# A change to a kernel

A Trainium2 kernel in raw Bass. Each change is traced through the code before it is run; then its result is given, and at the end why.

## The inputs

From the reference program:

~~~python
kernel_name = 'mk_adj_ffn_d1_adj_r2_e188a3'
~~~

The reference program's inputs, by name, type and shape:

~~~text
x: float32 [3327, 128]
adj: float32 [3327, 3327]
L0_gnn_gat_W: float32 [3, 128, 128]
L0_gnn_gat_a: float32 [3, 256, 1]
L0_gnn_edge_Wih: float32 [384, 128]
L0_gnn_edge_Whh: float32 [384, 128]
L0_gnn_edge_bih: float32 [384]
L0_gnn_edge_bhh: float32 [384]
L0_gnn_node_Wih: float32 [384, 128]
L0_gnn_node_Whh: float32 [384, 128]
L0_gnn_node_bih: float32 [384]
L0_gnn_node_bhh: float32 [384]
L0_ffn_gamma: float32 [128]
L0_ffn_beta: float32 [128]
L0_ffn_Wr: float32 [128, 8]
L0_ffn_br: float32 [8]
L0_ffn_W1: float32 [8, 128, 256]
L0_ffn_b1: float32 [8, 256]
L0_ffn_W2: float32 [8, 256, 128]
L0_ffn_b2: float32 [8, 128]
~~~

## The kernel

This version passes the check below. Parts that the changes do not touch are left out, as marked.

~~~python
from contextlib import ExitStack
import concourse.bass as bass
from concourse import mybir
import numpy as np
N = 3327
H = 128
HEADS = 3
TILES = -(-N // 128)
NP = TILES * 128
CHUNK = 512
CHUNKS = [(c, min(CHUNK, NP - c)) for c in range(0, NP, CHUNK)]
PARTS = ((0, 12), (12, TILES))
THIRDS = ((0, 8), (8, 16), (16, TILES))
SLOT = 8
ROWS = 3
SLOTS = 4
ALPHA = 0.2
NEG_INF = -9e15
LOWEST = -3e38
EPS = 1e-5
E = 8
HID = 256
HALVES = HID // 128
BLOCK = 416
BLOCKS = NP // BLOCK
SCORES = 2 * HEADS
STAT = 3
UW = 32
HE = H + SCORES + HEADS
GROWS = STAT * E
FREE = 2
def host_constants():
    ident = np.eye(128, dtype=np.float32)
# ... lines 34 to 44 left out
    iota = np.tile(np.arange(-E, 0, dtype=np.float32), (128, 1))
    return ident, sum_parts, pick_score, pick_expert, iota
class InOrder:
    def __init__(self, engine, semaphore):
        self.engine, self.semaphore, self.value = engine, semaphore, 0
    def done(self, instruction):
        instruction.then_inc(self.semaphore, 1)
        self.value = self.value + 1
        self.engine.wait_ge(self.semaphore, self.value)
GRU = {
# ... lines 55 to 59 left out
START = 10
def signalled(who, g, steps, back=0):
    each = GRU[who] if who == "settled" else len(GRU[who])
    return g * each + (START + steps - back * each)
def apart(engine, waits):
    engine.sem_inc(waits, 1)
def tiles_by_four(engine, first, end, body):
    rounds = (end - first) // SLOTS
    with engine.Fori(0, rounds) as p:
        for k in range(SLOTS):
            body(SLOTS * p + (first + k), k)
    for t in range(first + rounds * SLOTS, end):
        body(t, t % SLOTS)
class Steps:
    def __init__(self, engine, who, g, own=None):
        self.engine, self.who, self.g, self.own = engine, who, g, own
        self.signals, self.chain = [], 0
    def after(self, semaphore, who, name, back=0):
        self.engine.wait_ge(semaphore, signalled(who, self.g, GRU[who].index(name) + 1, back))
    def step(self, instruction, semaphore, name):
        self.signals.append(name)
        instruction.then_inc(semaphore, 1)
    def settled(self, instruction):
        self.chain += 1
        instruction.then_inc(self.own, 1)
        self.engine.wait_ge(self.own, signalled("settled", self.g, self.chain))
    def end(self):
        assert self.signals == GRU[self.who], self.signals
        assert self.own is None or self.chain == GRU["settled"], self.chain
def graph_layer_kernel(nc, x, x_t, adj_rows, adj_cols, diag, ident_in, sum_parts_in, pick_score_in,
# ... lines 90 to 93 left out
    ALU = mybir.AluOpType
    ACT = mybir.ActivationFunctionType
    AX = mybir.AxisListType
    ctx = ExitStack()
    with ctx:
        def sb(name, shape, dt=f32):
            return ctx.enter_context(nc.sbuf_tensor(name, shape, dt))
        def sem(name):
            return ctx.enter_context(nc.semaphore(name))
        psum = ctx.enter_context(nc.psum_tensor("psum", [128, 8 * 512], f32))
        bank = [psum[:, b * 512:(b + 1) * 512] for b in range(8)]
# ... lines 105 to 111 left out
        h_tile = sb("h_tile", [128, 2, HE])
        u_tile = sb("u_tile", [128, SLOTS, 2 * UW], bf16)
        node_w = sb("node_w", [128, 2, 3 * H])
        u_parts = sb("u_parts", [128, TILES, 2 * UW], bf16)
        ident = sb("ident", [128, 128])
# ... lines 117 to 136 left out
        NU = TILES * SCORES
# ... lines 138 to 145 left out
        masks = work[:, 0:SLOTS * CHUNK].bitcast(bf16).rearrange("p (b m c) -> p b m c", b=SLOTS, m=2)
# ... lines 147 to 150 left out
        RING = 2 * SLOT + 2
# ... lines 152 to 156 left out
        def carve(buffer, widths):
            views, at = [], 0
            for width in widths:
                views.append(buffer[:, at:at + width])
                at += width
            assert at <= buffer.shape[-1], (at, buffer.shape)
            return views
        (x_feat, xn, w1_f, w2_f) = carve(
            big[:, 0:RING * CHUNK + 2 * HEADS * CHUNK], [NP, NP, E * HID, E * HID])
# ... lines 166 to 175 left out
        (gw_f, bias_in_f, bias_f, gamma_sb, beta_sb, wr_sb, br_bc, b1_f, b2_sb, iota) = carve(
            u_parts[:, :, :].rearrange("p t c -> p (t c)").bitcast(f32),
            [HEADS * H, 12, 6, 1, 1, E, E, E * HALVES, H, E])
# ... lines 179 to 183 left out
        x_nm = heads[:, 2, :].rearrange("p (t f) -> p t f", f=H)
        RW = TILES * E
        (logit, rest, hot1, hot2, spare_f, gate, gbf_f, gparts_f, small_f) = (
            v for v in carve(work[:, 0:4096], [RW] * 6 + [RW // 2, STAT * RW, 6 * TILES]))
        logit, rest, hot1, hot2, picked, gate = (
            v.rearrange("p (t e) -> p t e", e=E) for v in (logit, rest, hot1, hot2, spare_f, gate))
        gbf = gbf_f.bitcast(bf16).rearrange("p (t e) -> p t e", e=E)
        gparts = gparts_f.rearrange("p (t q e) -> p t q e", q=STAT, e=E)
        first, second, where, gap, w_first, w_second = (small_f[:, k * TILES:(k + 1) * TILES] for k in range(6))
        act_f = work[:, 4096:4096 + 4 * BLOCK]
        act_h = act_f.rearrange("p (b a n) -> p b a n", b=2, a=HALVES)
        prod_h = heads[:, 0, 0:4 * BLOCK].rearrange("p (b a n) -> p b a n", b=2, a=HALVES)
        y_sb = heads[:, 1, 0:2 * BLOCK].rearrange("p (b n) -> p b n", b=2)
        x_in, small_in, gatw_in, consts = sem("x_in"), sem("small_in"), sem("gatw_in"), sem("consts")
        dve_order, pool_order = sem("dve_order"), sem("pool_order")
        h_ready, ht_psum, ht_ready = sem("h_ready"), sem("ht_psum"), sem("ht_ready")
        var_ready, root_ready = sem("var_ready"), sem("root_ready")
        v_psum, v_ready, u_clear, u_psum, u_ready = (sem(n) for n in (
            "v_psum", "v_ready", "u_clear", "u_psum", "u_ready"))
        a_in = [sem("a_in0"), sem("a_in1")]
        a_clear, a_tile, a_mask, a_used, a_sums, a_kept = (sem(f"a_{n}") for n in (
            "clear", "tile", "mask", "used", "sums", "kept"))
        s_psum, s_scaled, s_ready, s_stored = sem("s_psum"), sem("s_scaled"), sem("s_ready"), sem("s_stored")
        b_psum, b_ready, c_psum, c_ready, f_ready = (sem("b_psum"), sem("b_ready"), sem("c_psum"),
                                                     sem("c_ready"), sem("f_ready"))
        PATHS = ("plain", "signed")
        r_in = [sem(f"r_in{i}") for i in range(ROWS)]
        r_in_signed, r_free_signed = sem("r_in_signed"), sem("r_free_signed")
        r_max, r_exp, r_order = ({v: sem(f"{n}_{v}") for v in PATHS} for n in ("r_max", "r_exp", "r_order"))
        q_ready = sem("q_ready")
        h_in = [sem(f"h_in{i}") for i in range(3)]
        h_clear, h_copied, h_used, h_sums, h_kept = (sem(f"h_{n}") for n in (
            "clear", "copied", "used", "sums", "kept"))
        rows_done = sem("rows_done")
        k_ready, k_psum, k_rows, k_stored = (sem(f"k_{n}") for n in ("ready", "psum", "rows", "stored"))
        k_in = [sem("k_in0"), sem("k_in1")]
        d_stored, d_in = sem("d_stored"), sem("d_in")
        g_in = [sem(f"g_in{i}") for i in range(3)]
        g_y, g_e, g_w, g_mm, g_sums, g_kept = (sem("g_y"), sem("g_e"), sem("g_w"), sem("g_mm"),
                                               sem("g_sums"), sem("g_kept"))
        g_clear, g_relu, g_order_dve, g_tile = (sem(f"g_{n}") for n in ("clear", "relu", "order_dve", "tile"))
        early_in, pick_in, late_in, t_ready = sem("early_in"), sem("pick_in"), sem("late_in"), sem("t_ready")
        dense_in = sem("dense_in")
        by_pe, by_act, by_dve, dense_order = sem("by_pe"), sem("by_act"), sem("by_dve"), sem("dense_order")
        n_turned, n_normed, n_back, n_input = (sem(f"n_{n}") for n in ("turned", "normed", "back", "input"))
        l_psum, l_gap, l_weights, l_parts, l_turned, l_gates, l_rows = (
            sem(f"l_{n}") for n in ("psum", "gap", "weights", "parts", "turned", "gates", "rows"))
        m_hid, m_gate, m_act, m_prod, m_used, m_y, m_out = (
            sem(f"m_{n}") for n in ("hid", "gate", "act", "prod", "used", "y", "out"))
        m_stored = [sem("m_stored0"), sem("m_stored1")]
        dve_waits, pool_waits = sem("dve_waits"), sem("pool_waits")
        NCH = len(CHUNKS)
        EARLY_LOADS = 16
        parities = range(2)
        GROUPS = [(q, range(4 * q, min(4 * q + 4, TILES))) for q in range(-(-TILES // 4))]
        def stretches(c):
            for third, (t0, t1) in enumerate(THIRDS):
                yield t0, t0 + SLOT, (3 * c + third) % 2 * SLOT
            yield THIRDS[2][0] + SLOT, TILES, 2 * SLOT
        block = ctx.enter_context(nc.Block())
        @block.sync
        def _(sp):
# ... lines 246 to 250 left out
            for i in range(HEADS):
                sp.dma_start(att_vec[:, i, :], gat_a[i].rearrange("(s p) o -> p (s o)", p=128),
                             allow_slow_non_contiguous=True).then_inc(gatw_in, 16)
            for c, (c0, w) in enumerate(CHUNKS):
                for part, (t0, t1) in enumerate(PARTS):
                    if c > 0:
                        sp.wait_ge(a_used, TILES * (c - 1) + t1 + SLOTS)
                    src = adj_cols[t0 * 128:t1 * 128, c0:c0 + w].rearrange("(t p) c -> p t c", p=128)
                    sp.dma_start(cols[:, t0:t1, 0:w], src).then_inc(a_in[part], 16)
            def load_third(c, third, to, used, credit, loaded):
                c0, w = CHUNKS[c]
                t0, t1 = THIRDS[third]
                n = 3 * c + third
                if n >= 2:
                    sp.wait_ge(used, TILES * ((n - 2) // 3) + THIRDS[(n - 2) % 3][1] + credit)
                for a, b, at in ((t0, t0 + SLOT, n % 2 * SLOT), (t0 + SLOT, t1, 2 * SLOT)):
                    if a < b:
                        sp.dma_start(to[:, at:at + b - a, 0:w], adj_cols[a * 128:b * 128, c0:c0 + w]
                                     .rearrange("(t p) c -> p t c", p=128)).then_inc(loaded[third], 16)
            sp.wait_ge(a_used, TILES * NCH + SLOTS)
            for t in range(2):
                sp.dma_start(row[t], adj_rows[t * 128:(t + 1) * 128, :]).then_inc(r_in[t], 16)
# ... lines 273 to 313 left out
            for dst, src in early:
                sp.dma_start(dst, src, allow_slow_non_contiguous=True).then_inc(early_in, 16)
            sp.wait_ge(rows_done, 1)
            sp.dma_start(wih_e, edge_wih_t).then_inc(early_in, 16)
            sp.dma_start(whh_e, edge_whh_t).then_inc(early_in, 16)
            def to_all(k, i0, out, first, end):
                return sp.dma_start(out[:, :, first:end],
                                    stats_dram[i0:i0 + HEADS, first:end].partition_broadcast(128)).then_inc(k, 16)
# ... lines 322 to 324 left out
            for c, (c0, w) in enumerate(CHUNKS):
                for third, (t0, t1) in enumerate(THIRDS):
# ... lines 327 to 338 left out
                    load_third(c, third, ring, g_w, SLOTS, g_in)
            sp.wait_ge(g_w, TILES * NCH + SLOTS)
            for dst, src in ((x_feat, x_t), (diag_bc, diag.partition_broadcast(128))):
                sp.dma_start(dst, src).then_inc(late_in, 16)
            sp.wait_ge(g_mm, TILES * NCH + FREE)
            sp.dma_start(pick32[0:32, :, :], pick_expert_in).then_inc(pick_in, 16)
            sp.dma_start(w1_sb, w1.rearrange("e d f -> d e f")).then_inc(dense_in, 16)
            sp.dma_start(w2_sb, w2.rearrange("e (a p) d -> p e a d", p=128)).then_inc(dense_in, 16)
            with sp.Fori(0, BLOCKS // 2) as g:
                for b in parities:
                    sp.wait_ge(m_out, 2 * g + b + 1 + FREE)
                    sp.dma_start(out_t[:, bass.ds((2 * g + b) * BLOCK, BLOCK)], y_sb[:, b, :])\
                        .then_inc(m_stored[b], 16)
# ... lines 352 to 354 left out
        def _(pool):
# ... lines 356 to 358 left out
            nc.gpsimd.affine_select(out=off_diag[:, :], in_=off_diag[:, :], compare_op=ALU.not_equal,
                                    fill=0.0, base=0, pattern=[[-1, 128]], channel_multiplier=1)\
                .then_inc(consts, 1)
            def clear_diagonal(c, t, tile):
                c0, w = CHUNKS[c]
                if c0 <= t * 128 < c0 + w:
                    crossed = tile[:, t * 128 - c0:t * 128 - c0 + 128]
                    order.done(nc.gpsimd.affine_select(
                        out=crossed, in_=crossed, compare_op=ALU.not_equal, fill=0.0, base=0,
                        pattern=[[-1, 128]], channel_multiplier=1))
            pool.wait_ge(u_ready, 1)
            for c, (c0, w) in enumerate(CHUNKS):
                for part, (t0, t1) in enumerate(PARTS):
                    pool.wait_ge(a_in[part], 16 * (c + 1))
                    for t in range(t0, t1):
                        clear_diagonal(c, t, cols[:, t, :])
                    nc.gpsimd.nop().then_inc(a_clear, 1)
                    def copy_vectors(t, k):
                        n = TILES * c
                        pool.wait_ge(a_used, t + (n + 1))
                        nc.gpsimd.tensor_copy(u_tile[:, (n + k) % SLOTS, :],
                                              u_parts[:, bass.ds(t, 1), :].squeeze(1)).then_inc(a_tile, 1)
                    tiles_by_four(pool, t0, t1, copy_vectors)
            def feed(to, loaded, cleared, used, copied):
                for c in range(NCH):
                    for third, (t0, t1) in enumerate(THIRDS):
                        at = (3 * c + third) % 2 * SLOT
                        pool.wait_ge(loaded[third], (32 if third == 2 else 16) * (c + 1))
                        for t in range(t0, t1):
                            clear_diagonal(c, t, to[:, at + t - t0 if t < t0 + SLOT else SLOT + t - t0, :])
                        nc.gpsimd.nop().then_inc(cleared, 1)
                        with pool.Fori(0, (t1 - t0) // 2) as p:
                            for b in parities:
                                t = 2 * p + (t0 + b)
                                pool.wait_ge(used, TILES * c + 1 + t)
                                nc.gpsimd.tensor_copy(h_tile[:, b, 0:H], h[:, bass.ds(t, 1), 0:H].squeeze(1))\
                                    .then_inc(copied, 1)
            pool.wait_ge(h_ready, len(GROUPS))
            feed(ring_h, h_in, h_clear, h_used, h_copied)
            pool.wait_ge(h_used, TILES * NCH + FREE)
            feed(ring, g_in, g_clear, g_mm, g_tile)
        @block.scalar
        def _(act):
            def root(k):
                act.wait_ge(var_ready, k + 1)
                nc.scalar.activation(stats[:, 1, :], stats[:, 0, :], ACT.Sqrt).then_inc(root_ready, 1)
            root(0)
            for q in range(-(-TILES // 4)):
                n = min(4, TILES - 4 * q) * 128
                act.wait_ge(ht_psum, q + 1)
                nc.scalar.activation(h_t[:, q * 512:q * 512 + n], bank[q % 2][:, 0:n], ACT.Copy)\
                    .then_inc(ht_ready, 1)
            for c in range(NCH + 1):
                if c < NCH:
                    c0, w = CHUNKS[c]
                    act.wait_ge(a_sums, c + 1)
                    nc.scalar.activation(score_parts[:, c0:c0 + w], bank[c % 2][0:32, 0:w], ACT.Copy)\
                        .then_inc(a_kept, 1)
                    act.wait_ge(s_psum, c + 1)
                    if c >= 2:
                        act.wait_ge(s_ready, c - 1)
                    nc.scalar.activation(scaled[:, c % 2, 0:w], bank[2 + c % 2][0:32, 0:w], ACT.Copy,
                                         scale=ALPHA).then_inc(s_scaled, 1)
                if c >= 1:
                    c0, w = CHUNKS[c - 1]
                    for i in range(HEADS):
                        q = HEADS * (c - 1) + i
                        act.wait_ge(b_psum, q + 1)
# ... lines 427 to 430 left out
            def denominators_plain():
                nc.scalar.nop().then_inc(r_exp["plain"], HEADS + 1)
                with act.Fori(0, TILES // 2) as p:
                    for b in parities:
# ... lines 435 to 443 left out
            def denominators_signed():
                nc.scalar.nop().then_inc(r_exp["signed"], FREE)
                for head in range(HEADS):
                    with act.Fori(0, TILES // 2) as p:
                        for b in parities:
                            act.wait_ge(r_max["signed"], 2 * p + (TILES * head + b + 1))
                            nc.scalar.activation(masked[b], masked[b], ACT.Exp,
                                                 bias=neg_max[:, head, bass.ds(2 * p + b, 1)],
                                                 accum_out=denom[:, head, bass.ds(2 * p + b, 1)])\
                                .then_inc(r_exp["signed"], 1)
                act.wait_ge(r_exp["signed"], HEADS * TILES + FREE)
            with act.If(signed > 0):
                denominators_signed()
            with act.Else():
                denominators_plain()
            nc.scalar.nop().then_inc(rows_done, 1)
            act.wait_ge(k_psum, 1)
            nc.scalar.activation(by_row[:, 0, :], bank[7][0:HEADS * TILES, 0:128], ACT.Copy, scale=-1.0)\
# ... lines 462 to 468 left out
            LAST = HEADS - 1
            def exponentials(v):
                for c, (c0, w) in enumerate(CHUNKS):
                    if v == "signed":
                        with act.Fori(0, TILES) as t:
                            act.wait_ge(g_y, t + (TILES * c + 1))
                            place = wexp[:, 0:2, :, 0:w].rearrange("p b i c -> p (b i) c")
                            nc.scalar.activation(place, place, ACT.Exp, scale=-1.0).then_inc(g_e, 1)
                        continue
                    def tile(t, k):
                        n = TILES * c
                        slot = (n + k) % SLOTS
                        place = wexp[:, slot, LAST, 0:w]
                        act.wait_ge(g_w, t + (n + 1))
                        nc.scalar.activation(place, rowbuf[:, LAST, c0:c0 + w], ACT.Relu,
                                             bias=h[:, bass.ds(t, 1), H + SCORES + LAST]).then_inc(g_relu, 1)
                        act.wait_ge(g_y, t + (n + 1))
                        both = wexp[:, slot, 0:LAST, 0:w]
                        nc.scalar.activation(both, both, ACT.Exp, scale=-1.0)
                        act.wait_ge(g_relu, t + (n + 1))
                        nc.scalar.activation(place, place, ACT.Exp, scale=-1.0).then_inc(g_e, 1)
                    if c < 2:
                        act.wait_ge(k_in[c], 16)
# ... lines 492 to 543 left out
        def _(dve):
# ... lines 545 to 562 left out
                def inverse_root():
                    nc.vector.tensor_scalar(value, variance, EPS, None, ALU.add).then_inc(var_ready, 1)
                    roots.append(1)
                    dve.wait_ge(root_ready, len(roots))
                    order.done(nc.vector.reciprocal(inv, inv))
                    order.done(nc.vector.tensor_tensor(spare, inv, inv, ALU.mult))
                    order.done(nc.vector.tensor_tensor(spare, spare, value, ALU.mult))
                    order.done(nc.vector.tensor_scalar(spare, spare, -0.5, 1.5, ALU.mult, ALU.add))
                    order.done(nc.vector.tensor_tensor(inv, inv, spare, ALU.mult))
# ... lines 572 to 605 left out
                    def make_masks(t, k):
                        n = TILES * c
                        place = (n + k) % SLOTS
                        dve.wait_ge(a_used, t + (n + 1))
                        tile = cols[:, bass.ds(t, 1), 0:w].squeeze(1)
                        nc.vector.tensor_scalar(masks[:, place, 0, 0:w], tile, 0.0, None, ALU.is_gt)
                        nc.vector.tensor_scalar(masks[:, place, 1, 0:w], tile, 0.0, None, ALU.is_lt)\
                            .then_inc(a_mask, 1)
# ... lines 614 to 632 left out
            def maxima_plain():
                step = r_order["plain"]
                nc.vector.nop().then_inc(r_max["plain"], ROWS * HEADS)
                EACH = 6
                def clear_row(p, j):
                    b, turn = j % ROWS, j // ROWS
                    dve.wait_ge(r_in[b], 32 * p + 16 * (turn + 1))
                    crossed = row[b][:, bass.ds((EACH * p + j) * 128, 128)]
                    nc.vector.tensor_tensor(crossed, crossed, off_diag[:, :], ALU.mult).then_inc(step, 1)
                def mask_row(p, j):
                    b = j % ROWS
                    dve.wait_ge(step, 2 * EACH * p + (2 * j + 1))
                    nc.vector.tensor_scalar(row[b], row[b], 0.0, -NEG_INF, ALU.is_le, ALU.mult).then_inc(step, 1)
                def take(p, j, last=False):
                    ahead = (p, j + 1) if j < EACH - 1 else (p + 1, 0)
                    dve.wait_ge(step, 2 * EACH * p + (2 * j + 2))
# ... lines 649 to 667 left out
            def maxima_signed():
                step = r_order["signed"]
                nc.vector.nop().then_inc(r_free_signed, 1)
                EACH = 7
                for head in range(HEADS):
# ... lines 673 to 705 left out
                                                    row_max[:, 2:3], -1.0, None, ALU.mult)\
                                .then_inc(r_max["signed"], 1)
            with dve.If(signed > 0):
                maxima_signed()
                dve.wait_ge(r_max["signed"], HEADS * TILES)
            with dve.Else():
                maxima_plain()
            dve.wait_ge(rows_done, 1)
            order.done(nc.vector.tensor_scalar(inv_denom[:, :, :], denom[:, :, :], float(HEADS), None, ALU.mult))
            nc.vector.reciprocal(inv_denom[:, :, :], inv_denom[:, :, :]).then_inc(k_ready, 1)
            def keep(c):
                c0, w = CHUNKS[c]
                dve.wait_ge(g_sums, c + 1)
                if c == 0:
                    dve.wait_ge(d_in, 16)
                for i in range(HEADS):
                    nc.vector.tensor_tensor(heads[:, i, c0:c0 + w], heads[:, i, c0:c0 + w],
                                            bank[3 * (c % 2) + i][:, 0:w], ALU.mult).then_inc(g_kept, 1)
            def products_signed():
                nc.vector.nop().then_inc(g_w, SLOTS)
                for c, (c0, w) in enumerate(CHUNKS):
                    if c < 2:
                        dve.wait_ge(k_in[c], 16)
                    for first, end, at in stretches(c):
                        dve.wait_ge(g_clear, 3 * c + min(first // SLOT, 2) + 1)
                        with dve.Fori(0, end - first) as p:
                            n, t = TILES * c + first, p + first
                            for s in parities:
                                for i in range(HEADS):
                                    last = nc.vector.tensor_scalar(
                                        wexp[:, s, i, 0:w], rowbuf[:, i, c0:c0 + w],
                                        h[:, bass.ds(t, 1), H + HEADS * s + i], 0.0, ALU.subtract, ALU.max)
                            last.then_inc(g_y, 1)
                            dve.wait_ge(g_e, p + (n + 1))
                            dve.wait_ge(g_mm, p + (n + 2))
                            for s, part in enumerate((ALU.max, ALU.min)):
                                for i in range(HEADS):
# ... lines 743 to 747 left out
                            nc.vector.tensor_tensor(wadj[:, 0, :, 0:w], wadj[:, 0, :, 0:w],
                                                    wadj[:, 1, :, 0:w], ALU.add).then_inc(g_w, 1)
                    keep(c)
            def products_plain():
                nc.vector.nop().then_inc(g_w, SLOTS)
                def distance(c, t, k):
                    c0, w = CHUNKS[c]
                    n = TILES * c
                    dve.wait_ge(g_w, t + (n + 1))
                    for i in range(HEADS - 1):
                        last = nc.vector.tensor_scalar(wexp[:, (n + k) % SLOTS, i, 0:w], rowbuf[:, i, c0:c0 + w],
                                                       h[:, bass.ds(t, 1), H + i], 0.0, ALU.subtract, ALU.max)
                    last.then_inc(g_y, 1)
                def product(c, t, k, place):
                    c0, w = CHUNKS[c]
                    n = TILES * c
                    dve.wait_ge(g_e, t + (n + 1))
                    dve.wait_ge(g_mm, t + (n + 1))
                    nc.vector.tensor_tensor(wadj[:, k % 2, :, 0:w], wexp[:, (n + k) % SLOTS, :, 0:w],
                                            ring[:, bass.ds(place, 1), 0:w].broadcast_to([128, HEADS, w]),
                                            ALU.mult).then_inc(g_w, 1)
                dve.wait_ge(k_in[0], 16)
                distance(0, 0, 0)
                for c in range(NCH):
                    for first, end, at in stretches(c):
                        dve.wait_ge(g_clear, 3 * c + min(first // SLOT, 2) + 1)
                        if end - first < SLOTS:
                            for t in range(first, end):
# ... lines 776 to 793 left out
            for c in range(2):
                nc.vector.tensor_tensor(bias[:, c, :], bias_in[:, 2 * c, :], bias_in[:, 2 * c + 1, :], ALU.add)\
                    .then_inc(t_ready, 1)
            nc.vector.nop().then_inc(by_dve, START)
            nc.vector.nop().then_inc(dense_order, START)
            with dve.Fori(0, BLOCKS // 2) as gg:
                for b in parities:
# ... lines 801 to 803 left out
                    def candidate(gru, reset, bank_in, bank_hn, name):
                        at.settled(nc.vector.scalar_tensor_tensor(
                            out=reset, in0=bank_hn[:, 0:BLOCK], scalar=bias_in[:, 2 * gru + 1, 2:3], in1=reset,
                            op0=ALU.add, op1=ALU.mult))
                        at.step(nc.vector.scalar_tensor_tensor(
                            out=reset, in0=bank_in[:, 0:BLOCK], scalar=bias_in[:, 2 * gru, 2:3], in1=reset,
                            op0=ALU.add, op1=ALU.add), by_dve, name + " candidate")
                    def mix(out, update, cand, name):
                        at.after(by_act, "act", name + " tanh")
                        at.settled(nc.vector.tensor_tensor(out, h_t[:, here], cand, ALU.subtract))
                        at.settled(nc.vector.tensor_tensor(out, out, update, ALU.mult))
                        at.settled(nc.vector.tensor_tensor(out, out, cand, ALU.add))
# ... lines 816 to 832 left out
            def spread_out(value):
                return value.unsqueeze(2).broadcast_to(wide)
            def largest(values, best, hot):
                order.done(nc.vector.tensor_reduce(best, values, AX.X, ALU.max))
                order.done(nc.vector.tensor_tensor(picked, values, spread_out(best), ALU.is_equal))
                order.done(nc.vector.tensor_tensor(picked, picked, codes, ALU.mult))
                order.done(nc.vector.tensor_reduce(where, picked, AX.X, ALU.min))
                order.done(nc.vector.tensor_tensor(hot, codes, spread_out(where), ALU.is_equal))
# ... lines 841 to 846 left out
            largest(rest, second, hot2)
            nc.vector.tensor_tensor(gap, first, second, ALU.subtract).then_inc(l_gap, 1)
            dve.wait_ge(l_weights, 1)
            nc.vector.tensor_tensor(hot1, hot1, spread_out(w_first), ALU.mult)
            order.done(nc.vector.tensor_tensor(hot2, hot2, spread_out(w_second), ALU.mult))
            order.done(nc.vector.tensor_tensor(gate, hot1, hot2, ALU.add))
            for q in range(STAT):
                order.done(nc.vector.tensor_copy(gbf, gate))
                order.done(nc.vector.tensor_copy(gparts[:, :, q, :], gbf))
                if q < STAT - 1:
                    order.done(nc.vector.tensor_tensor(gate, gate, gparts[:, :, q, :], ALU.subtract))
            nc.vector.nop().then_inc(l_parts, 1)
            for q, tiles in GROUPS:
                w = len(tiles) * 128
                dve.wait_ge(l_gates, q + 1)
                nc.vector.tensor_copy(gates_t[0:GROWS, q * 512:q * 512 + w],
                                      gates_bf[0:GROWS, q * 512:q * 512 + w]).then_inc(l_rows, 1)
            nc.vector.nop().then_inc(m_prod, FREE)
            nc.vector.nop().then_inc(m_out, FREE)
            for b in parities:
                nc.vector.nop().then_inc(m_stored[b], 16)
            with dve.Fori(0, BLOCKS // 2) as gg:
                for gb in parities:
                    for e in range(E):
                        b, n = e % 2, E * gb + e
                        dve.wait_ge(m_act, 2 * E * gg + (n + 1))
                        dve.wait_ge(m_gate, 2 * E * gg + (n + 1))
                        dve.wait_ge(m_used, 2 * E * gg + (n + 1))
                        nc.vector.tensor_tensor(
                            prod_h[:, b, :, :], act_h[:, b, :, :],
                            bank[4 + b][:, 0:BLOCK].unsqueeze(1).broadcast_to([128, HALVES, BLOCK]), ALU.mult)\
                            .then_inc(m_prod, 1)
                    dve.wait_ge(m_y, 2 * gg + (gb + 1))
                    dve.wait_ge(m_stored[gb], 16 * gg + 16)
                    nc.vector.tensor_tensor(y_sb[:, gb, :], bank[6 + gb][:, 0:BLOCK],
                                            x_feat[:, bass.ds((2 * gg + gb) * BLOCK, BLOCK)], ALU.add)\
                        .then_inc(m_out, 1)
        @block.tensor
        def _(pe):
            pe.wait_ge(small_in, 48)
            pe.wait_ge(consts, 2)
            pe.wait_ge(gatw_in, 16 * (1 + HEADS))
            for i in range(HEADS):
                last = nc.tensor.matmul(bank[2][:, 2 * i:2 * i + 2], gat_wt_sb[:, i, :], att_vec[:, i, :],
                                        start=True, stop=True)
# ... lines 892 to 908 left out
            last.then_inc(u_psum, 1)
            def clear(out, free=None):
                m = out.shape[0]
                return nc.tensor.matmul(out, zero_bf[:, 0:m], zero_bf[:, 0:out.shape[1]], start=True, stop=False)
            def close(out):
                m = out.shape[0]
                return nc.tensor.matmul(out, zero_bf[:, 0:m], zero_bf[:, 0:out.shape[1]], start=False, stop=True)
            pe.wait_ge(u_ready, 1)
            for c in range(NCH + 2):
                if 1 <= c <= NCH:
                    c0, w = CHUNKS[c - 1]
                    pe.wait_ge(a_kept, c)
                    if c >= 3:
                        pe.wait_ge(s_ready, c - 2)
                    nc.tensor.matmul(bank[2 + (c - 1) % 2][0:32, 0:w], sum_parts[:, :],
                                     score_parts[:, c0:c0 + w], start=True, stop=True).then_inc(s_psum, 1)
                if c >= 2:
                    c0, w = CHUNKS[c - 2]
                    pe.wait_ge(s_ready, c - 1)
                    for i in range(HEADS):
                        q = HEADS * (c - 2) + i
                        if q >= 2:
                            pe.wait_ge(b_ready, q - 1)
                        nc.tensor.matmul(bank[4 + q % 2][:, 0:w], pick_score[:, i, :], scores[:, c0:c0 + w],
                                         start=True, stop=True).then_inc(b_psum, 1)
                    for t in range(c0 // 128, (c0 + w) // 128):
                        last = nc.tensor.matmul(bank[6][:, t * SCORES:(t + 1) * SCORES],
                                                scores[:, t * 128:(t + 1) * 128], ident[0:32, 0:SCORES],
                                                start=True, stop=True)
                    last.then_inc(c_psum, 1)
                if c < NCH:
                    w = CHUNKS[c][1]
                    parts = bank[c % 2][0:32, 0:w]
                    last = clear(parts)
                    if c == 0:
                        last.then_inc(a_used, SLOTS)
                    def add_up(t, k):
                        n = TILES * c
                        place = (n + k) % SLOTS
                        pe.wait_ge(a_tile, t + (n + 1))
                        pe.wait_ge(a_mask, t + (n + 1))
                        nc.tensor.matmul(parts, u_tile[:, place, 0:UW], masks[:, place, 0, 0:w], start=False,
                                         stop=False)
                        nc.tensor.matmul(parts, u_tile[:, place, UW:2 * UW], masks[:, place, 1, 0:w], start=False,
                                         stop=False).then_inc(a_used, 1)
                    tiles_by_four(pe, 0, TILES, add_up)
                    close(parts).then_inc(a_sums, 1)
            pe.wait_ge(f_ready, 1)
            signed = pe.value_load(flag[0:1, 0:1])
            pe.wait_ge(c_ready, 1)
            pe.wait_ge(b_ready, HEADS * NCH)
            for c, (c0, w) in enumerate(CHUNKS):
                last = clear(bank[c][:, 0:w])
                if c == 0:
                    last.then_inc(h_used, FREE)
                for first, end, at in stretches(c):
                    with pe.Fori(0, (end - first) // 2) as p:
                        for b in parities:
                            pe.wait_ge(h_copied, 2 * p + (TILES * c + first + b + 1))
                            nc.tensor.matmul(bank[c][:, 0:w], h_tile[:, b, 0:H],
                                             ring_h[:, bass.ds(2 * p + (at + b), 1), 0:w].squeeze(1), start=False,
                                             stop=False).then_inc(h_used, 1)
                last = close(bank[c][:, 0:w])
            last.then_inc(h_sums, 1)
            pe.wait_ge(rows_done, 1)
            nc.tensor.transpose(bank[7][0:HEADS * TILES, 0:128], neg_max[:, :, :].rearrange("p i t -> p (i t)"),
                                ident[:, :]).then_inc(k_psum, 1)
            pe.wait_ge(h_kept, NCH)
            pe.wait_ge(k_ready, 1)
            nc.tensor.transpose(bank[7][0:HEADS * TILES, 128:256], inv_denom[:, :, :].rearrange("p i t -> p (i t)"),
                                ident[:, :]).then_inc(k_psum, 1)
            def sum_heads(v):
                for c, (c0, w) in enumerate(CHUNKS):
                    if c >= 2:
                        pe.wait_ge(g_kept, HEADS * (c - 1))
                    sums = [bank[3 * (c % 2) + i][:, 0:w] for i in range(HEADS)]
                    for out in sums:
                        last = clear(out)
                    if c == 0:
                        last.then_inc(g_mm, FREE)
                    with pe.Fori(0, TILES // 2) as p:
                        for b in parities:
                            pe.wait_ge(g_tile, 2 * p + (TILES * c + b + 1))
                            pe.wait_ge(g_w, 2 * p + (TILES * c + b + 1 + SLOTS))
                            for i in range(HEADS):
                                last = nc.tensor.matmul(sums[i], h_tile[:, b, 0:H],
                                                        wadj[:, b if v == "plain" else 0, i, 0:w],
                                                        start=False, stop=False)
                            last.then_inc(g_mm, 1)
                    for out in sums:
                        last = close(out)
                    last.then_inc(g_sums, 1)
            with pe.If(signed > 0):
                sum_heads("signed")
            with pe.Else():
                sum_heads("plain")
            nc.tensor.nop().then_inc(by_pe, START)
            pe.wait_ge(g_kept, HEADS * NCH)
            pe.wait_ge(early_in, 16 * (EARLY_LOADS + 2))
            with pe.Fori(0, BLOCKS // 2) as gg:
                for b in parities:
                    here = bass.ds((2 * gg + b) * BLOCK, BLOCK)
                    at = Steps(pe, "pe", 2 * gg + b)
                    attention = gru_tmp[:, b, 0, :]
                    def both(out, gru, a, inp):
                        wih, whh = gru_w[gru]
                        nc.tensor.matmul(out[:, 0:BLOCK], wih[:, a * H:(a + 1) * H], inp, start=True, stop=False)
                        return nc.tensor.matmul(out[:, 0:BLOCK], whh[:, a * H:(a + 1) * H], h_t[:, here],
                                                start=False, stop=True)
                    def single(out, w, inp):
                        return nc.tensor.matmul(out[:, 0:BLOCK], w[:, 2 * H:3 * H], inp, start=True, stop=True)
# ... lines 1020 to 1031 left out
                    at.after(by_act, "act", "node gates", back=1)
                    at.after(by_act, "act", "attention")
                    both(bank[5], 1, 0, attention)
                    both(bank[6], 1, 1, attention)
                    at.step(single(bank[7], wih_n, attention), by_pe, "node")
                    at.end()
            pe.wait_ge(by_dve, signalled("dve", BLOCKS, 0))
            for q, tiles in GROUPS:
                for t in tiles:
                    last = nc.tensor.transpose(bank[q][:, (t - tiles[0]) * 128:(t - tiles[0] + 1) * 128],
                                               x_feat[:, t * 128:(t + 1) * 128], ident[:, :])
                last.then_inc(n_turned, 1)
            for q, tiles in GROUPS:
                pe.wait_ge(n_normed, q + 1)
                for t in tiles:
                    last = nc.tensor.transpose(bank[q][:, (t - tiles[0]) * 128:(t - tiles[0] + 1) * 128],
                                               x_nm[:, t, :], ident[:, :])
                last.then_inc(n_back, 1)
            for q, tiles in GROUPS:
                pe.wait_ge(n_input, q + 1)
                for t in tiles:
                    last = nc.tensor.matmul(bank[7][:, t * E:(t + 1) * E], xn[:, t * 128:(t + 1) * 128], wr_sb,
                                            start=True, stop=True)
            last.then_inc(l_psum, 1)
            pe.wait_ge(l_parts, 1)
            for q, tiles in GROUPS:
                for t in tiles:
                    last = nc.tensor.transpose(bank[q][0:GROWS, (t - tiles[0]) * 128:(t - tiles[0] + 1) * 128],
                                               gparts[:, t].rearrange("p q e -> p (q e)"), ident[:, :])
                last.then_inc(l_turned, 1)
            pe.wait_ge(l_rows, len(GROUPS))
            pe.wait_ge(dense_in, 32)
            nc.tensor.nop().then_inc(m_used, FREE)
            with pe.Fori(0, BLOCKS // 2) as gg:
                for gb in parities:
                    here = bass.ds((2 * gg + gb) * BLOCK, BLOCK)
                    y = bank[6 + gb][:, 0:BLOCK]
                    pe.wait_ge(m_out, 2 * gg + (gb + 1))
                    nc.tensor.matmul(y, b2_sb[0:GROWS, :], gates_t[0:GROWS, here], start=True, stop=False)
                    def down(e):
                        pe.wait_ge(m_prod, 2 * E * gg + (E * gb + e + 1 + FREE))
                        for a in range(HALVES):
                            last = nc.tensor.matmul(y, w2_sb[:, e, a, :], prod_h[:, e % 2, a, :], start=False,
                                                    stop=False)
                        last.then_inc(m_used, 1)
                        return last
                    for e in range(E):
                        b, n = e % 2, E * gb + e
                        pe.wait_ge(m_prod, 2 * E * gg + (n + 1))
                        for a in range(HALVES):
                            last = nc.tensor.matmul(bank[2 * b + a][:, 0:BLOCK],
                                                    w1_sb[:, e, a * 128:(a + 1) * 128], xn[:, here],
                                                    start=True, stop=True)
                        last.then_inc(m_hid, 1)
                        nc.tensor.matmul(bank[4 + b][:, 0:BLOCK], pick_bf[0:GROWS, e, :], gates_bf[0:GROWS, here],
                                         start=True, stop=True).then_inc(m_gate, 1)
                        if e >= 1:
                            down(e - 1)
                    down(E - 1)
                    close(y).then_inc(m_y, 1)
def kernel(**inputs):
    import concourse.bacc as bacc
    from concourse.bass_utils import run_bass_kernel_spmd
    def arr(name):
        return np.ascontiguousarray(inputs[name])
    x, adj = arr("x"), arr("adj")
    x_pad = np.zeros((NP, H), x.dtype)
    x_pad[:N] = x
    rows = np.zeros((NP, NP), adj.dtype)
    rows[:N, :N] = adj
    ident, sum_parts, pick_score, pick_expert, iota = host_constants()
    data = [("x", x_pad), ("x_t", x_pad.T), ("adj_rows", rows), ("adj_cols", rows.T), ("diag", rows.diagonal()),
            ("ident", ident), ("sum_parts", sum_parts), ("pick_score", pick_score),
            ("pick_expert", pick_expert), ("iota", iota), ("gat_w", arr("L0_gnn_gat_W")),
            ("gat_w_t", arr("L0_gnn_gat_W").transpose(0, 2, 1)), ("gat_a", arr("L0_gnn_gat_a")),
            ("edge_wih_t", arr("L0_gnn_edge_Wih").T), ("edge_whh_t", arr("L0_gnn_edge_Whh").T),
            ("edge_bih", arr("L0_gnn_edge_bih")), ("edge_bhh", arr("L0_gnn_edge_bhh")),
            ("node_wih_t", arr("L0_gnn_node_Wih").T), ("node_whh_t", arr("L0_gnn_node_Whh").T),
            ("node_bih", arr("L0_gnn_node_bih")), ("node_bhh", arr("L0_gnn_node_bhh")),
            ("gamma", arr("L0_ffn_gamma")), ("beta", arr("L0_ffn_beta")), ("wr", arr("L0_ffn_Wr")),
            ("br", arr("L0_ffn_br")), ("w1", arr("L0_ffn_W1")), ("b1", arr("L0_ffn_b1")),
            ("w2", arr("L0_ffn_W2")), ("b2", arr("L0_ffn_b2"))]
    nc = bacc.Bacc("TRN2", target_bir_lowering=False, num_devices=1)
    arrays, args = {}, []
    for name, a in data:
        a = np.ascontiguousarray(a)
        arrays[f"{name}_dram"] = a
        args.append(nc.dram_tensor(f"{name}_dram", a.shape, mybir.dt.from_np(a.dtype),
                                   kind="ExternalInput").ap())
    out = nc.dram_tensor("out_dram", (H, NP), mybir.dt.float32, kind="ExternalOutput").ap()
    scratch = [nc.dram_tensor(name, (SCORES, NP), mybir.dt.float32, kind="Internal").ap()
               for name in ("scores_dram", "stats_dram")]
    graph_layer_kernel(nc, *args, out, *scratch)
    result = run_bass_kernel_spmd(nc, [arrays], core_ids=[0])
    return np.ascontiguousarray(result.results[0]["out_dram"][:, :N].T)
~~~

## The check

Each version is built for the chip and then run in the instruction-level simulator with its race detector on. The run must end, and the outputs must be finite and agree with the reference within bounds. A version can fail by a data race, a semaphore race, a deadlock, NaN or inf, wrong values, a read of memory that it has not written, or a refusal by the build. The simulator fills memory that was never written with NaN and refuses most reads of bytes that still belong to an earlier tile. The race detector takes semaphore waits and drains, with what follows from them, as order. Queue order serves between TensorE's matmuls and transposes, except in the row-tile case below; on another engine it does not order a compute instruction's write after an earlier compute instruction's read, whatever the distance. It also counts as data races, when nothing orders them, two engines on one PSUM bank and 32-partition quadrant, reads included; two matmuls from different row tiles of one tiling mode into one bank and quadrant; and two Pool instructions in which different Q7 cores both read or both write the same 16 partitions, the cores being counted from each operand's start partition. A wait on an engine's compute instruction covers its earlier compute instructions. Most reads of SBUF or PSUM bytes last written under another tensor's name are refused, padding included.

## Change 1, to the kernel above

~~~diff
--- before.py
+++ after.py
@@ -201,8 +201,8 @@
         v_psum, v_ready, u_clear, u_psum, u_ready = (sem(n) for n in (
             "v_psum", "v_ready", "u_clear", "u_psum", "u_ready"))
         a_in = [sem("a_in0"), sem("a_in1")]
-        a_clear, a_tile, a_mask, a_used, a_sums, a_kept = (sem(f"a_{n}") for n in (
-            "clear", "tile", "mask", "used", "sums", "kept"))
+        a_clear, a_tile, a_mask, a_used, a_kept = (sem(f"a_{n}") for n in (
+            "clear", "tile", "mask", "used", "kept"))
         s_psum, s_scaled, s_ready, s_stored = sem("s_psum"), sem("s_scaled"), sem("s_ready"), sem("s_stored")
         b_psum, b_ready, c_psum, c_ready, f_ready = (sem("b_psum"), sem("b_ready"), sem("c_psum"),
                                                      sem("c_ready"), sem("f_ready"))
@@ -219,8 +219,7 @@
         k_in = [sem("k_in0"), sem("k_in1")]
         d_stored, d_in = sem("d_stored"), sem("d_in")
         g_in = [sem(f"g_in{i}") for i in range(3)]
-        g_y, g_e, g_w, g_mm, g_sums, g_kept = (sem("g_y"), sem("g_e"), sem("g_w"), sem("g_mm"),
-                                               sem("g_sums"), sem("g_kept"))
+        g_y, g_e, g_w, g_mm, g_kept = (sem(f"g_{n}") for n in ("y", "e", "w", "mm", "kept"))
         g_clear, g_relu, g_order_dve, g_tile = (sem(f"g_{n}") for n in ("clear", "relu", "order_dve", "tile"))
         early_in, pick_in, late_in, t_ready = sem("early_in"), sem("pick_in"), sem("late_in"), sem("t_ready")
         dense_in = sem("dense_in")
@@ -228,8 +227,8 @@
         n_turned, n_normed, n_back, n_input = (sem(f"n_{n}") for n in ("turned", "normed", "back", "input"))
         l_psum, l_gap, l_weights, l_parts, l_turned, l_gates, l_rows = (
             sem(f"l_{n}") for n in ("psum", "gap", "weights", "parts", "turned", "gates", "rows"))
-        m_hid, m_gate, m_act, m_prod, m_used, m_y, m_out = (
-            sem(f"m_{n}") for n in ("hid", "gate", "act", "prod", "used", "y", "out"))
+        m_hid, m_gate, m_act, m_prod, m_used, m_out = (
+            sem(f"m_{n}") for n in ("hid", "gate", "act", "prod", "used", "out"))
         m_stored = [sem("m_stored0"), sem("m_stored1")]
         dve_waits, pool_waits = sem("dve_waits"), sem("pool_waits")
         NCH = len(CHUNKS)
@@ -411,7 +410,7 @@
             for c in range(NCH + 1):
                 if c < NCH:
                     c0, w = CHUNKS[c]
-                    act.wait_ge(a_sums, c + 1)
+                    act.wait_ge(a_used, TILES * (c + 1) + SLOTS)
                     nc.scalar.activation(score_parts[:, c0:c0 + w], bank[c % 2][0:32, 0:w], ACT.Copy)\
                         .then_inc(a_kept, 1)
                     act.wait_ge(s_psum, c + 1)
@@ -715,7 +714,7 @@
             nc.vector.reciprocal(inv_denom[:, :, :], inv_denom[:, :, :]).then_inc(k_ready, 1)
             def keep(c):
                 c0, w = CHUNKS[c]
-                dve.wait_ge(g_sums, c + 1)
+                dve.wait_ge(g_mm, TILES * (c + 1) + FREE)
                 if c == 0:
                     dve.wait_ge(d_in, 16)
                 for i in range(HEADS):
@@ -876,7 +875,7 @@
                             prod_h[:, b, :, :], act_h[:, b, :, :],
                             bank[4 + b][:, 0:BLOCK].unsqueeze(1).broadcast_to([128, HALVES, BLOCK]), ALU.mult)\
                             .then_inc(m_prod, 1)
-                    dve.wait_ge(m_y, 2 * gg + (gb + 1))
+                    dve.wait_ge(m_used, 2 * E * gg + (E * (gb + 1) + FREE))
                     dve.wait_ge(m_stored[gb], 16 * gg + 16)
                     nc.vector.tensor_tensor(y_sb[:, gb, :], bank[6 + gb][:, 0:BLOCK],
                                             x_feat[:, bass.ds((2 * gg + gb) * BLOCK, BLOCK)], ALU.add)\
@@ -939,20 +938,23 @@
                 if c < NCH:
                     w = CHUNKS[c][1]
                     parts = bank[c % 2][0:32, 0:w]
-                    last = clear(parts)
                     if c == 0:
-                        last.then_inc(a_used, SLOTS)
-                    def add_up(t, k):
+                        nc.tensor.nop().then_inc(a_used, SLOTS)
+                    def add_up(t, k, first=False, last=False):
                         n = TILES * c
                         place = (n + k) % SLOTS
                         pe.wait_ge(a_tile, t + (n + 1))
                         pe.wait_ge(a_mask, t + (n + 1))
-                        nc.tensor.matmul(parts, u_tile[:, place, 0:UW], masks[:, place, 0, 0:w], start=False,
+                        nc.tensor.matmul(parts, u_tile[:, place, 0:UW], masks[:, place, 0, 0:w], start=first,
                                          stop=False)
-                        nc.tensor.matmul(parts, u_tile[:, place, UW:2 * UW], masks[:, place, 1, 0:w], start=False,
-                                         stop=False).then_inc(a_used, 1)
-                    tiles_by_four(pe, 0, TILES, add_up)
-                    close(parts).then_inc(a_sums, 1)
+                        done = nc.tensor.matmul(parts, u_tile[:, place, UW:2 * UW], masks[:, place, 1, 0:w],
+                                                start=False, stop=last)
+                        done.then_inc(a_used, 1)
+                        return done
+                    for t in range(SLOTS):
+                        add_up(t, t, first=t == 0)
+                    tiles_by_four(pe, SLOTS, TILES - 1, add_up)
+                    add_up(TILES - 1, (TILES - 1) % SLOTS, last=True)
             pe.wait_ge(f_ready, 1)
             signed = pe.value_load(flag[0:1, 0:1])
             pe.wait_ge(c_ready, 1)
@@ -982,22 +984,21 @@
                     if c >= 2:
                         pe.wait_ge(g_kept, HEADS * (c - 1))
                     sums = [bank[3 * (c % 2) + i][:, 0:w] for i in range(HEADS)]
-                    for out in sums:
-                        last = clear(out)
                     if c == 0:
-                        last.then_inc(g_mm, FREE)
-                    with pe.Fori(0, TILES // 2) as p:
+                        nc.tensor.nop().then_inc(g_mm, FREE)
+                    def add_pair(p, first=False, last=False):
                         for b in parities:
                             pe.wait_ge(g_tile, 2 * p + (TILES * c + b + 1))
                             pe.wait_ge(g_w, 2 * p + (TILES * c + b + 1 + SLOTS))
                             for i in range(HEADS):
-                                last = nc.tensor.matmul(sums[i], h_tile[:, b, 0:H],
+                                done = nc.tensor.matmul(sums[i], h_tile[:, b, 0:H],
                                                         wadj[:, b if v == "plain" else 0, i, 0:w],
-                                                        start=False, stop=False)
-                            last.then_inc(g_mm, 1)
-                    for out in sums:
-                        last = close(out)
-                    last.then_inc(g_sums, 1)
+                                                        start=first and b == 0, stop=last and b == 1)
+                            done.then_inc(g_mm, 1)
+                    add_pair(0, first=True)
+                    with pe.Fori(1, TILES // 2 - 1) as p:
+                        add_pair(p)
+                    add_pair(TILES // 2 - 1, last=True)
             with pe.If(signed > 0):
                 sum_heads("signed")
             with pe.Else():
@@ -1041,17 +1042,19 @@
                     last = nc.tensor.transpose(bank[q][:, (t - tiles[0]) * 128:(t - tiles[0] + 1) * 128],
                                                x_feat[:, t * 128:(t + 1) * 128], ident[:, :])
                 last.then_inc(n_turned, 1)
-            for q, tiles in GROUPS:
-                pe.wait_ge(n_normed, q + 1)
-                for t in tiles:
-                    last = nc.tensor.transpose(bank[q][:, (t - tiles[0]) * 128:(t - tiles[0] + 1) * 128],
-                                               x_nm[:, t, :], ident[:, :])
-                last.then_inc(n_back, 1)
-            for q, tiles in GROUPS:
-                pe.wait_ge(n_input, q + 1)
-                for t in tiles:
-                    last = nc.tensor.matmul(bank[7][:, t * E:(t + 1) * E], xn[:, t * 128:(t + 1) * 128], wr_sb,
-                                            start=True, stop=True)
+            for q in range(len(GROUPS) + 1):
+                if q < len(GROUPS):
+                    tiles = GROUPS[q][1]
+                    pe.wait_ge(n_normed, q + 1)
+                    for t in tiles:
+                        last = nc.tensor.transpose(bank[q][:, (t - tiles[0]) * 128:(t - tiles[0] + 1) * 128],
+                                                   x_nm[:, t, :], ident[:, :])
+                    last.then_inc(n_back, 1)
+                if q >= 1:
+                    pe.wait_ge(n_input, q)
+                    for t in GROUPS[q - 1][1]:
+                        last = nc.tensor.matmul(bank[7][:, t * E:(t + 1) * E], xn[:, t * 128:(t + 1) * 128], wr_sb,
+                                                start=True, stop=True)
             last.then_inc(l_psum, 1)
             pe.wait_ge(l_parts, 1)
             for q, tiles in GROUPS:
@@ -1072,9 +1075,8 @@
                         pe.wait_ge(m_prod, 2 * E * gg + (E * gb + e + 1 + FREE))
                         for a in range(HALVES):
                             last = nc.tensor.matmul(y, w2_sb[:, e, a, :], prod_h[:, e % 2, a, :], start=False,
-                                                    stop=False)
+                                                    stop=e == E - 1 and a == HALVES - 1)
                         last.then_inc(m_used, 1)
-                        return last
                     for e in range(E):
                         b, n = e % 2, E * gb + e
                         pe.wait_ge(m_prod, 2 * E * gg + (n + 1))
@@ -1088,7 +1090,6 @@
                         if e >= 1:
                             down(e - 1)
                     down(E - 1)
-                    close(y).then_inc(m_y, 1)
 def kernel(**inputs):
     import concourse.bacc as bacc
     from concourse.bass_utils import run_bass_kernel_spmd
~~~

### Trace

1. Hunks in order.
- Semaphores `a_sums`, `g_sums` and `m_y` go; the other `g_` names are rebuilt.
- ACT's score copy waits on `a_used` at `TILES * (c + 1) + SLOTS`, then reads `bank[c % 2]`.
- `keep` waits on `g_mm` at `TILES * (c + 1) + FREE`, then reads `bank[3 * (c % 2) + i]`.
- DVE's `y_sb` add waits on `m_used`, then reads `bank[6 + gb]`.
- PE score phase: `clear` and `close` go; a nop gives the first `a_used` credit; tile 0 carries `start`, tile 25 `stop`; the loop is peeled.
- `sum_heads`: the same treatment, with a nop on `g_mm` and `Fori(1, TILES // 2 - 1)`.
- Logit matmuls into bank 7 interleave with the back transposes into `bank[q]`.
- `down`: the last matmul carries `stop`; the `close` on `m_y` goes.

2. Constants: TILES = 26, NP = 3328, NCH = 7 (last width 256), BLOCKS = 8, 7 GROUPS (the last with two tiles).

3. Score loop coverage. `for t in range(SLOTS)` does 0..3. `tiles_by_four(pe, SLOTS, TILES - 1, add_up)` has rounds = 21 // 4 = 5, so t = 4..23 with k = t % 4; the remainder is t = 24 with k = 0. The peeled tail is t = 25, k = 1. Pool runs (0, 12) and (12, 26), both starts divisible by 4, so k = t % 4 there too. With c = 1, n = 26, tile 25 uses slot (26 + 1) % 4 = 3 for `u_tile` on both sides. Every tile occurs once.

4. Accumulation. Does the first write reset the bank? Tile 0's plus matmul has `start=first`, True; its minus matmul has `start=False` on the same 32 x w output, so it adds. The Trainium skill's PSUM page says the flag clears written-bits of the whole bank over the written quadrants and that the output overwrites. Each group covers the same columns with every matmul, so nothing stale is added. The `stop` falls on the minus matmul of tile 25, last in the group.

5. ACT's new wait. `a_used` starts at 4 and gains 1 per tile: 30 after chunk 0, 56 after chunk 1, 186 after chunk 6. `TILES * (c + 1) + SLOTS` gives 30, 56, 186. The increment sits on the last matmul of the tile, and the TensorE page has matmuls complete in program order, so the bank is final. While ACT reads bank 0 for chunk 0, PE may write bank 1. Chunk 2 into bank 0 follows `pe.wait_ge(a_kept, c)` with c = 2. No shared bank.

6. The nop on `a_used`. A nop does not signal completion of earlier matmuls, as the PSUM page warns. What is released by it? Pool's writes to `u_tile` slots and DVE's writes to `masks` in `work`, for tiles 0..3. `u_tile` has no printed earlier PE read. For `work`, any earlier PE read precedes `last.then_inc(u_psum, 1)`, the final PE matmul before the phase. The nop stands behind `pe.wait_ge(u_ready, 1)`; the producer of `u_ready` is left out, but by name and by Pool's use it publishes `u_parts`, built from the `u_psum` result. That makes the earlier matmuls complete before the nop. Tile 4 onwards needs real increments: t = 4 waits for 5, which is tile 0 done.

7. `sum_heads` coverage. `add_pair(0)` does tiles 0, 1; the loop p = 1..11 does 2..23; `add_pair(12)` does 24, 25. `start=first and b == 0` applies to all three heads, each in its own bank; `stop=last and b == 1` closes all three. Waits at p = 12, c = 0: `g_tile` 25 and 26, `g_w` 29 and 30; g_w starts at SLOTS and has one increment per tile in either path as printed. A nonzero loop start is new here, but a range of start and end is what the two arguments express.

8. `keep`'s wait. `g_mm` is 2 + 26(c + 1): 28 for chunk 0, 184 for chunk 6, equal to the wait. The increment is on the third head's matmul, so the other heads are done by program order. Chunk 1 uses banks 3-5 while 0-2 are read; chunk 2 waits `g_kept` at `HEADS * (c - 1)` = 3. Closed by that line.

9. The nop on `g_mm`. Released: Pool's `h_tile` for tiles 0, 1 and DVE's `wadj` for tiles 0, 1 (signed: tile 0, waiting for 2). `h_tile` was last read by the h phase; Pool has `pool.wait_ge(h_used, TILES * NCH + FREE)` first. `wadj`'s place is left out; if it overlies bytes read by h-phase matmuls, PE itself waited `h_kept`, NCH, before the nop, and those copies follow `h_sums`. The only PE work between is the transposes of `neg_max` and `inv_denom`; the first is upstream of `k_in[0]`, on which DVE waits, and `inv_denom` is a live table.

10. Semaphore races. Are nop and matmul increments on one semaphore ambiguous? Both are PE's, the one nop comes before all the matmuls that increment, and waits are thresholds. SP's `g_mm` wait of 184 before the `w1_sb` loads keeps its value and meaning: all matmuls reading `wadj` done.

11. MoE phase. `m_used` starts at 2, plus 8 per block. Block 0 (gg = 0, gb = 0) waits 10; block 1 waits 18; block 7 (gg = 3, gb = 1) waits 48 + 16 + 2 = 66. Sums: 10, 18, 66. `down(E - 1)` runs at each block's end with `stop` at e = 7, a = 1. Does it block? It needs `m_prod` of e = 7, which DVE issues before its new wait. PE's next block uses the other y bank, and reuse waits `m_out`. Closed.

12. Interleave. At q = 0: transposes of group 0, `n_back` 1. At q = 1: `n_normed` 2, group 1 transposes, `n_back` 2, then `n_input` 1, logits of group 0. At q = 7: `n_input` 7, logits of tiles 24, 25, then `l_psum`. Can it lock? Group q's input follows its own `n_back`, issued one group earlier. The producers, with normalise, are left out; from the printed waits PE now needs `n_input` 1 before `n_back` 3, which fails only if group 0's input waits on a later group.

13. Interleave memory. Logits go to bank 7 and transposes to banks 0-6, so readers of `bank[q]` meet no new writer. `n_input` q publishes `xn` of group q - 1, whose columns later groups do not share. Each logit matmul starts and stops itself; clearing written-bits in bank 7 leaves earlier data. The later transposes into `bank[q]` still follow all seven `n_input`. Closed so far as the lines show.

14. Leftovers. `clear` and `close` remain for the h phase, and `down`'s dropped return is unused. The shadowed names `first`, `last` are local parameters, and `last` for `l_psum` is set at q = 7.

15. Weighing. No fault was found. The riskiest new access is DVE's `wadj` write released by a nop, closed by `pe.wait_ge(h_kept, NCH)` and `k_in[0]`; next is the interleave with its unseen producers. The forecast is a pass.

Verdict before the run: it passes the check (chance of passing: 88 in 100).

### Result

The version passed the check.

## Why change 1 passed

A near version failed with a data race:

~~~text
PsumBankConflict: PSUM bank conflict (core 0): Activation READ(psum) and the earlier PE WRITE(psum) both use PSUM bank 0, partitions 0-31, and nothing orders them: the earlier instruction is PE instruction #107 and engine Activation is only synchronized with PE instructions through #99.
Prior Instruction I-11313 :  PE Matmult out=[dt.float32@psum_set:[[4096, 32], [1, 512]]] in=[dt.bfloat16@work_set+1536:[[12288, 128], [1, 512]], dt.bfloat16@u_tile_set+96:[[256, 128], [1, 32]]] start_tensor_calc=False stop_tensor_calc=True tile_size=(128, 32) tile_position=(0, 0)  update:S[a_used]++1
[cut]
~~~

From that version to this one (the hunks that bear on the fault; 7 others are left out):

~~~diff
--- before.py
+++ after.py
@@ -412,5 +411,5 @@
                 if c < NCH:
                     c0, w = CHUNKS[c]
-                    act.wait_ge(a_sums, c + 1)
+                    act.wait_ge(a_used, TILES * (c + 1) + SLOTS)
                     nc.scalar.activation(score_parts[:, c0:c0 + w], bank[c % 2][0:32, 0:w], ACT.Copy)\
                         .then_inc(a_kept, 1)
@@ -957,5 +956,4 @@
                     tiles_by_four(pe, SLOTS, TILES - 1, add_up)
                     add_up(TILES - 1, (TILES - 1) % SLOTS, last=True)
-                    nc.tensor.nop().then_inc(a_sums, 1)
             pe.wait_ge(f_ready, 1)
             signed = pe.value_load(flag[0:1, 0:1])
~~~

The easy break is ACT's copy out of `bank[c % 2]` once `a_sums` is gone. It holds through `act.wait_ge(a_used, TILES * (c + 1) + SLOTS)`: the nop gives 4, each of 26 tiles adds 1, so the wait is 30 for chunk 0, and the thirtieth increment sits on tile 25's second matmul, the last writer.

The near version had the same matmuls but signalled by `nc.tensor.nop().then_inc(a_sums, 1)`. Its message names PE instruction #107, a matmul with `stop_tensor_calc=True` and `update:S[a_used]++1`. The operand offsets fit chunk 0, tile 25: mask offset 1536 and `u_tile` offset 96 are both slot 1, second part. ACT was synchronized only through #99, so the nop's increment did not cover that matmul.

The deciding rule is the PSUM page's: a trailing nop is not a completion signal, and the increment belongs on the producing matmul. The message agrees. In the starting kernel `close(parts).then_inc(a_sums, 1)`, itself a matmul, gave the order.

`keep` (28 for chunk 0, 184 for chunk 6) and the `y_sb` add (10 for block 0, 66 for block 7) wait on counts alike. The near version's lines for `g_sums` and `m_y` are not printed; nops there would likely have failed the same way, but the message shows only the `a_sums` fault.

On a chip. No chip run of this version is shown, and a pass in the simulator leaves that open.

The trace in hindsight. The forecast was right. Step 5 decided it: 30, 56 and 186 recount, with the increment on the tile's last matmul and completion in program order. Steps 8 and 11 repeat that for 28, 184, 10, 18 and 66. Step 6 cited the nop rule, though for the starting credits; step 15 ranked the `wadj` credit first, while the near failure lay at step 5's copy.

One sentence of step 5 is false: PE cannot write bank 1 while ACT reads bank 0 for chunk 0, because at c = 1 `pe.wait_ge(a_kept, c)` stands before chunk 1's matmuls. The order is stricter than the step says, so its conclusion holds.

Steps 6, 9, 12 and 13 rested partly on left-out lines: the producers of `u_ready`, `h_kept`, `k_in` and `n_input`, and the place of `wadj`. The pass settles for the simulator, on these inputs, that the credits race nowhere on the path run and that the interleave does not lock.

To carry over. When a closing matmul that carried a semaphore is removed, check that the reader's wait now counts increments on the group's last matmul or a later one, initial credit included; a PE nop behind that matmul, with no PE wait that covers it and no drain between, does not order a PSUM read after it.
